# A change to a kernel

A Trainium2 kernel in Tile. Each change is traced through the code before it is run; then its result is given, and at the end why.

## The reference

~~~python
import numpy as np
import jax
import jax.numpy as jnp
def _softmax(x, axis=-1):
    return jax.nn.softmax(x, axis=axis)
def _gelu(x):
    return jax.nn.gelu(x, approximate=True)
def _silu(x):
    return jax.nn.silu(x)
def _sigmoid(x):
    return jax.nn.sigmoid(x)
def _layernorm(x, axis=-1, eps=1e-05):
    m = jnp.mean(x, axis=axis, keepdims=True)
    v = jnp.var(x, axis=axis, keepdims=True)
    return (x - m) / jnp.sqrt(v + eps)
def _scatter_add(tgt, idx, src, axis=0):
    return tgt.at[idx].add(src)
def _segment_sum(src, seg, n):
    return jax.ops.segment_sum(src, seg, n)
kernel_name = 'mk_sandwich_d1_jaxref_r8_67650f'
def setup_inputs(seed: int=0):
    np.random.seed(seed)
    _w = jnp.asarray
    def _L0_attn_setup():
        import jax, jax.numpy as jnp
        import numpy as np
        B, T, C = (4, 512, 256)
        key = jax.random.key(seed)
        k0, k1, k2, k3 = jax.random.split(key, 4)
        s = 0.02
        x = jax.random.normal(k0, (B, T, C), jnp.float32)
        W_act = jax.random.normal(k1, (C, 2 * C), jnp.float32) * s
        W_val = jax.random.normal(k2, (C, C), jnp.float32) * s
        W_rec = jax.random.normal(k3, (C, 2 * C), jnp.float32) * s
        return {'x': x, 'W_act': W_act, 'W_val': W_val, 'W_rec': W_rec}
    _L0_attn_in = _L0_attn_setup()
    def _L0_ffn_setup():
        import jax, jax.numpy as jnp
        import numpy as np
        B, S, H = (2, 64, 256)
        E, I, K = (64, 176, 6)
        NS = 2
        SH_I = I * NS
        key = jax.random.key(seed)
        ks = jax.random.split(key, 6)
        s = 0.02
        return {'hidden_states': jax.random.normal(ks[0], (B, S, H), jnp.float32), 'gate_w': jax.random.normal(ks[1], (E, H), jnp.float32) * s, 'experts_w1': jax.random.normal(ks[2], (E, I, H), jnp.float32) * s, 'experts_w2': jax.random.normal(ks[3], (E, H, I), jnp.float32) * s, 'shared_gate_up': jax.random.normal(ks[4], (2 * SH_I, H), jnp.float32) * s, 'shared_down': jax.random.normal(ks[5], (H, SH_I), jnp.float32) * s}
    _L0_ffn_in = _L0_ffn_setup()
    _d = {'L0_attn_x': _L0_attn_in['x'], 'L0_attn_W_act': _L0_attn_in['W_act'], 'L0_attn_W_val': _L0_attn_in['W_val'], 'L0_attn_W_rec': _L0_attn_in['W_rec'], 'L0_ffn_gate_w': _L0_ffn_in['gate_w'], 'L0_ffn_experts_w1': _L0_ffn_in['experts_w1'], 'L0_ffn_experts_w2': _L0_ffn_in['experts_w2'], 'L0_ffn_shared_gate_up': _L0_ffn_in['shared_gate_up'], 'L0_ffn_shared_down': _L0_ffn_in['shared_down']}
    _x0 = _d['L0_attn_x']
    _d['L0_attn_x'] = jax.random.normal(jax.random.fold_in(jax.random.key(seed), 1), (2, 512, 256), dtype=_x0.dtype)
    del _x0
    return _d
def reference(L0_attn_x, L0_attn_W_act, L0_attn_W_val, L0_attn_W_rec, L0_ffn_gate_w, L0_ffn_experts_w1, L0_ffn_experts_w2, L0_ffn_shared_gate_up, L0_ffn_shared_down):
    def _L0_attn_ref(x, W_act, W_val, W_rec):
        import jax, jax.numpy as jnp
        import numpy as np
        B, T, C = (4, 512, 256)
        Bx, Tx, Cx = x.shape
        shifted = jnp.concatenate([jnp.zeros_like(x[:, :1]), x[:, :-1]], axis=1)
        ct = jnp.concatenate([shifted, x], axis=-1)
        xv = jax.nn.sigmoid(jax.nn.relu(jnp.einsum('btk,ck->btc', ct, W_act)))
        z = xv.reshape(Bx, Tx, Cx // 2, 2)
        re, im = (z[..., 0], z[..., 1])
        mag = jnp.sqrt(re * re + im * im)
        m = jax.lax.cummax(mag, axis=1)
        re, im = (re / m, im / m)
        def cmul(a, b):
            ar, ai = a
            br, bi = b
            return (ar * br - ai * bi, ar * bi + ai * br)
        re_p, im_p = jax.lax.associative_scan(cmul, (re, im), axis=1)
        kv = jnp.stack([re_p, im_p], axis=-1).reshape(Bx, Tx, Cx)
        r = jax.nn.sigmoid(jax.nn.relu(jnp.einsum('btk,ck->btc', ct, W_rec)))
        return jnp.einsum('btk,ck->btc', kv, W_val) * r ** 4
    def _L0_ffn_ref(hidden_states, gate_w, experts_w1, experts_w2, shared_gate_up, shared_down):
        import jax, jax.numpy as jnp
        import numpy as np
        B, S, H = (2, 64, 256)
        E, I, K = (64, 176, 6)
        NS = 2
        SH_I = I * NS
        orig_shape = hidden_states.shape
        x = hidden_states.reshape(-1, orig_shape[-1])
        router_logits = x @ gate_w.T
        probs = jax.nn.softmax(router_logits, axis=-1)
        topk_w, topk_idx = jax.lax.top_k(probs, K)
        topk_w = topk_w / jnp.sum(topk_w, axis=-1, keepdims=True)
        combine = jnp.sum(jax.nn.one_hot(topk_idx, E, dtype=x.dtype) * topk_w[..., None], axis=1)
        h = jax.nn.silu(jnp.einsum('th,eih->tei', x, experts_w1))
        y = jnp.einsum('tei,ehi->teh', h, experts_w2)
        routed_out = jnp.einsum('teh,te->th', y, combine)
        gu = x @ shared_gate_up.T
        g, u = jnp.split(gu, 2, axis=-1)
        shared_out = jax.nn.silu(g) * u @ shared_down.T
        return (routed_out + shared_out).reshape(orig_shape)
    x = L0_attn_x
    x = x + _layernorm(_L0_attn_ref(_layernorm(x, axis=-1), L0_attn_W_act, L0_attn_W_val, L0_attn_W_rec), axis=-1)
    x = x + _layernorm(_L0_ffn_ref(_layernorm(x, axis=-1), L0_ffn_gate_w, L0_ffn_experts_w1, L0_ffn_experts_w2, L0_ffn_shared_gate_up, L0_ffn_shared_down), axis=-1)
    return x
_drawn_inputs = setup_inputs
def setup_inputs(seed=0):
    import zlib
    import numpy as np
    out = dict(_drawn_inputs(seed))
    spreads = {}
    factors = {}
    for name, (base, spread) in spreads.items():
        noise = np.random.default_rng([zlib.crc32(name.encode()), seed]).standard_normal(out[name].shape)
        drawn = base * np.exp(spread * noise) if base else spread * noise
        out[name] = jnp.asarray(drawn.astype(out[name].dtype))
    for name, factor in factors.items():
        out[name] = (out[name] * factor).astype(out[name].dtype)
    return out
~~~

## The kernel

This version passes the check below. Parts that the changes do not touch are left out, as marked.

~~~python
from contextlib import ExitStack
from itertools import cycle
import concourse.bass as bass
import concourse.tile as tile
from concourse import mybir
from concourse.bass import ts
from concourse.masks import make_identity
from concourse._compat import with_exitstack
F32 = mybir.dt.float32
BF16 = mybir.dt.bfloat16
I32 = mybir.dt.int32
U32 = mybir.dt.uint32
AF = mybir.ActivationFunctionType
ALU = mybir.AluOpType
AX = mybir.AxisListType
P = 128
B, T, C = 2, 512, 256
NT = B * T
NTT = NT // P
TPB = T // P
KC = C // P
E, I, TOPK = 64, 176, 6
IB = I - P
SH = 352
EPS = 1e-5
SH_CHUNKS = [(0, 128), (128, 128), (256, 96)]
CAP = NT
NOV = NT * TOPK // P
FLOAT = 1
G = 2
NG = E // G
DEST = C + E
ROW = DEST + E
WROW = 2 * I + C
HALF = P // 2
SEL = 131072.0
MAGIC = 12582912.0
NEG = -3.0e38
GONE = -3.3e38
FAR = 1048576.0
ORDERED = {mybir.EngineType.PE, mybir.EngineType.DVE, mybir.EngineType.Activation, mybir.EngineType.SP}
BEHIND = mybir.DependencyInfo(mybir.DependencyClass.NoSync, mybir.DependencyReason.DATA)
SYNC = mybir.DependencyInfo(mybir.DependencyClass.Sync, mybir.DependencyReason.DATA)
@with_exitstack
def block_kernel(ctx: ExitStack, tc, x, w_act, w_rec, w_val, gate, wa, wb, wb_one, sh_gu, sh_dn, out):
    nc = tc.nc
    const = ctx.enter_context(tc.tile_pool(name="const", bufs=1))
    data = ctx.enter_context(tc.tile_pool(name="data", bufs=1))
    stat = ctx.enter_context(tc.tile_pool(name="stat", bufs=4))
    FIRST, SECOND = 11, 8
    PAIR = G * WROW + C
    wpool = ctx.enter_context(tc.tile_pool(name="wpool", bufs=FIRST))
    arena = data.tile([P, SECOND * PAIR], F32, name="arena")
    carved = 0
    def carve(*shape):
        nonlocal carved
        size = 1
        for d in shape:
            size *= d
        assert carved + size <= SECOND * PAIR
        names = [f"d{i}" for i in range(len(shape))]
        t = arena[:, carved : carved + size].rearrange(
            f"p ({' '.join(names)}) -> p {' '.join(names)}", **dict(zip(names, shape))
        )
        carved += size
        return t
    dram = ctx.enter_context(tc.tile_pool(name="dram", bufs=1, space=bass.MemoryType.DRAM))
    ps = ctx.enter_context(tc.tile_pool(name="ps", bufs=6, space=bass.MemoryType.PSUM))
    mix_stack = ExitStack()
    work = mix_stack.enter_context(tc.tile_pool(name="work", bufs=2))
    mix = mix_stack.enter_context(tc.tile_pool(name="mix", bufs=1))
    x_sb = data.tile([P, NTT, C], F32, name="x_sb")
    w_act_sb = carve(4, C)
    w_rec_sb = carve(4, C)
    r4 = carve(NTT, C)
# ... lines 76 to 83 left out
    xnT = mix.tile([P, KC, B, T + 1], F32, name="xnT")
    w_val_sb = const.tile([P, 2, C], F32, name="w_val_sb")
    nc.sync.dma_start(w_val_sb, w_val.rearrange("r p c -> p r c"))
    gate_sb = const.tile([P, KC, E], F32, name="gate_sb")
    nc.sync.dma_start(gate_sb, gate.rearrange("(k p) e -> p k e", p=P))
    sh_gu_sb = const.tile([P, KC, 2 * SH], F32, name="sh_gu_sb")
    sh_dn_sb = carve(len(SH_CHUNKS), C)
    weights = {}
    def load_weights(g):
        n = g % (FIRST + SECOND)
        if n < FIRST:
            w = wpool.tile([P, PAIR], F32, tag="w", name="w_sb")
        else:
            w = arena[:, (n - FIRST) * PAIR : (n - FIRST + 1) * PAIR]
        wa_sb = w[:, : G * WROW].rearrange("p (g r) -> p g r", g=G)
        nc.sync.dma_start(wa_sb, wa[g * G : (g + 1) * G].rearrange("g p r -> p g r"))
        wb_sb = w[:HALF + IB, G * WROW :]
        nc.sync.dma_start(wb_sb, wb[g])
        weights[g] = (wa_sb, wb_sb)
    ident = const.tile([P, P], F32, name="ident")
    make_identity(nc, ident)
    eps_sb = const.tile([P, 1], F32, name="eps_sb")
    nc.gpsimd.memset(eps_sb, EPS)
    upper = const.tile([P, P], BF16, name="upper")
    nc.gpsimd.memset(upper, 1.0)
    nc.gpsimd.affine_select(
        out=upper, in_=upper, compare_op=ALU.is_ge, fill=0.0, base=0, pattern=[[1, P]],
        channel_multiplier=-1,
    )
    ones = const.tile([P, P], BF16, name="ones")
    nc.gpsimd.memset(ones, 1.0)
    big = const.tile([P, P], BF16, name="big")
    nc.gpsimd.memset(big, 0.0)
    nc.gpsimd.affine_select(
        out=big, in_=big, compare_op=ALU.not_equal, fill=SEL, base=0, pattern=[[-1, P]],
        channel_multiplier=1,
    )
    iota_i = carve(P).bitcast(I32)
    nc.gpsimd.iota(iota_i, pattern=[[1, P]], base=0, channel_multiplier=0)
    iota_f = const.tile([P, P], F32, name="iota_f")
    nc.gpsimd.tensor_copy(iota_f, iota_i)
    part_i = const.tile([P, 1], I32, name="part_i")
    nc.gpsimd.iota(part_i, pattern=[[0, 1]], base=0, channel_multiplier=1)
    part_f = const.tile([P, 1], F32, name="part_f")
    nc.gpsimd.tensor_copy(part_f, part_i)
    where = const.tile([P, NTT, 2], BF16, name="where")
    nc.gpsimd.tensor_scalar(where[:, :, 0], iota_f[:, :NTT], 1.0, None, ALU.add)
    nc.gpsimd.tensor_copy(where[:, :, 1], part_f.to_broadcast([P, NTT]))
    ecap = const.tile([P, E], BF16, name="ecap")
    nc.gpsimd.memset(ecap, 0.0)
    nc.gpsimd.tensor_scalar(ecap[0:1, :], iota_f[0:1, :E], float(CAP), None, ALU.mult)
    blank = const.tile([P, ROW], F32, name="blank")
    nc.gpsimd.memset(blank[:, :DEST], 0.0)
    nc.gpsimd.iota(blank[:, DEST:].bitcast(I32), pattern=[[0, E]], base=int(FAR), channel_multiplier=0)
    xs_d = dram.tile([E * CAP, ROW], F32, name="xs_d")
    xs_v = xs_d.rearrange("(e r) c -> r e c", e=E)
    for e in range(0, E, 16):
        nc.sync.dma_start(xs_v[:P, e : e + 16, :], blank.unsqueeze(1).to_broadcast([P, 16, ROW]))
    nc.sync.dma_start(sh_gu_sb, sh_gu.rearrange("(k p) j -> p k j", p=P))
    for j, (o, n) in enumerate(SH_CHUNKS):
        nc.sync.dma_start(sh_dn_sb[:n, j, :], sh_dn[o : o + n, :])
    tok_d = dram.tile([NT, ROW], F32, name="tok_d")
    tok_v = tok_d.rearrange("(i p) c -> p i c", p=P)
    for g in range(FIRST):
        load_weights(g)
    first_i = const.tile([P, NTT], I32, name="first_i")
    for i in range(NTT):
        nc.gpsimd.iota(
            first_i[:, i : i + 1],
            pattern=[[0, 1]],
            base=TOPK * i * P - 1,
            channel_multiplier=TOPK,
        )
    first_f = const.tile([P, NTT], F32, name="first_f")
    nc.gpsimd.tensor_copy(first_f, first_i)
    y_d = dram.tile([NT * TOPK, C], F32, name="y_d")
    y_sh = data.tile([P, NTT, C], F32, name="y_sh")
    order = ExitStack()
    order.enter_context(tc.manual_schedule(engines=ORDERED))
    def inverse_root(var, n, tag):
        r = stat.tile([P, n], F32, tag=tag, name=tag)
        nc.scalar.activation(r, var, AF.Ln, bias=eps_sb)
        nc.scalar.activation(r, r, AF.Exp, scale=-0.5)
        return r
    def logs():
        nc.scalar.preload_act_table_set("natural_log_exp_and_others")
    def measured(src, mv):
        st = stat.tile([P, 6], F32, tag="st", name="st")
        nc.vector.bn_stats(st, src)
        nc.vector.bn_aggr(mv, st)
    H = T // 2
    NPC = NT // H
    TPC = H // P
    nc.gpsimd.memset(xnT[:, :, :, 0:1], 0.0)
    zs = [mix.tile([P, 2, H + 1], F32, name=f"z{c}") for c in range(NPC)]
    mv1s, xns = {}, {}
    def norm_measure(c):
        mv = mv1s[c] = stat.tile([P, TPC, 2], F32, tag="mv", name="mv")
        for j in range(TPC):
            measured(x_sb[:, c * TPC + j, :], mv[:, j, :])
    def norm_apply(c):
        mv = mv1s.pop(c)
        rstd = inverse_root(mv[:, :, 1], TPC, "rstd2")
        xn = xns[c] = work.tile([P, TPC, C], F32, tag="xn", name="xn", bufs=NPC)
        for j in range(TPC):
            nc.vector.tensor_scalar(
                xn[:, j, :], x_sb[:, c * TPC + j, :], mv[:, j, 0:1], rstd[:, j : j + 1],
                ALU.subtract, ALU.mult,
            )
    def to_channels(c):
        b, u = divmod(c, 2)
        xn = xns.pop(c)
        pt = ps.tile([P, KC, H], F32, tag="ps", name="pt")
        for k in range(KC):
            for i in range(TPC):
                nc.tensor.transpose(pt[:, k, ts(i, P)], xn[:, i, ts(k, P)], ident)
        nc.scalar.copy(xnT[:, :, b, 1 + u * H : 1 + (u + 1) * H], pt)
    sqs, cms, rms = {}, {}, {}
    def project_z(c):
        b, u = divmod(c, 2)
        pz = ps.tile([P, 2, H], F32, tag="ps", name="pz")
# ... lines 205 to 215 left out
        sq = sqs[c] = mix.tile([P, 2, H], F32, tag="sq", name="sq", bufs=3)
        nc.scalar.activation(sq, zs[c][:, :, 1 : 1 + H], AF.Square)
    prs = {}
    def project_r(c):
        b, u = divmod(c, 2)
        pr = prs[c] = ps.tile([P, TPC, C], F32, tag="pr", name="pr", bufs=1)
# ... lines 222 to 231 left out
    def gate_sigmoid(c):
        pr = prs.pop(c)
        rr = r4[:, c * TPC : (c + 1) * TPC, :]
        nc.scalar.activation(rr, pr, AF.Sigmoid)
        nc.scalar.activation(rr, rr, AF.Square)
        nc.scalar.activation(rr, rr, AF.Square)
    def gate_logs(c):
        pr = prs.pop(c)
        rr = r4[:, c * TPC : (c + 1) * TPC, :]
        nc.scalar.activation(rr, pr, AF.Relu)
        yield
        nc.scalar.activation(rr, rr, AF.Exp, scale=-1.0)
        yield
        nc.scalar.activation(rr, rr, AF.Ln, bias=1.0)
        yield
        nc.scalar.activation(rr, rr, AF.Exp, scale=-4.0)
        yield
    class Turns:
        def __init__(self):
            self.clock, self.streams, self.last = 0.0, [], None
        def add(self, gen, ready=0.0, place=None, urgent=False):
            place = len(self.streams) if place is None else place
            self.streams.insert(place, [gen, self.clock + ready, None, urgent])
# ... lines 255 to 274 left out
    def spent(n):
        return 0.16 + n / 960
    def largest(c):
        sq = sqs[c]
        nc.vector.tensor_scalar(sq[:, 1, :], sq[:, 1, :], 0.25, None, ALU.max)
        yield spent(H / 2)
        nc.vector.scalar_tensor_tensor(sq[:, 0, :], sq[:, 0, :], 0.25, sq[:, 1, :], ALU.max, ALU.add)
        yield spent(H)
        cm = cms[c] = mix.tile([P, H], F32, tag="cm", name="cm", bufs=3)
        nc.vector.tensor_tensor_scan(
            cm, sq[:, 0, :], sq[:, 0, :], cms[c - 1][:, H - 1 :] if c % 2 else 0.0, ALU.max, ALU.max
        )
        yield spent(2 * H)
    def roots(c):
        sq, cm = sqs[c], cms[c]
        rm = rms[c] = mix.tile([P, H], F32, tag="rm", name="rm", bufs=2)
        nc.scalar.activation(sq[:, 1, :], cm, AF.Ln)
        nc.scalar.activation(rm, sq[:, 1, :], AF.Exp, scale=-0.5)
        nc.scalar.activation(sq[:, 1, :], rm, AF.Square)
    def divide(c):
        sq, cm, rm = sqs.pop(c), cms[c], rms.pop(c)
        nc.vector.scalar_tensor_tensor(sq[:, 0, :], sq[:, 1, :], -0.5, cm, ALU.mult, ALU.mult)
        yield spent(H)
        nc.vector.scalar_tensor_tensor(rm, sq[:, 0, :], 1.5, rm, ALU.add, ALU.mult)
        yield spent(H)
        zc = zs[c][:, :, 1 : 1 + H]
        nc.vector.scalar_tensor_tensor(
            zc, zc, 0.5, rm.unsqueeze(1).to_broadcast([P, 2, H]), ALU.max, ALU.mult
        )
        yield spent(2 * H)
    def times(dst, low):
        shape = list(dst.shape)
        m = mix.tile([P, 2 * H], F32, tag="m", name="m", bufs=2)
# ... lines 308 to 311 left out
        for u in range(2):
            h = m[:, u * H : u * H + 2 * size]
            if len(shape) == 3:
                h = h.rearrange("p (r n) -> p r n", r=2)
            else:
                h = h.rearrange("p (r n h) -> p r n h", r=2, n=shape[2])
            nc.vector.tensor_mul(h, dst, low[:, u : u + 1].to_broadcast(shape))
            halves.append(h)
        yield 2 * spent(2 * size) - 0.08
        nc.vector.tensor_sub(dst[:, 0], halves[0][:, 0], halves[1][:, 1])
        nc.vector.tensor_add(dst[:, 1], halves[0][:, 1], halves[1][:, 0])
        yield 2 * spent(size) - 0.08
    LEVELS = 3
    W = 1 << LEVELS
    def product(c):
        zc = zs[c]
        for k in range(LEVELS):
            h = 1 << k
            v = zc[:, :, 1 : 1 + H].rearrange("p r (n w) -> p r n w", w=2 * h)
            yield from times(v[:, :, :, 2 * h - 1], v[:, :, :, h - 1])
        if c % 2:
            yield from times(zc[:, :, W : W + 1], zc[:, :, 0:1])
        ends = zc[:, :, 1 : 1 + H].rearrange("p r (n w) -> p r n w", w=W)[:, :, :, W - 1]
        for k in range(H.bit_length() - 1 - LEVELS):
            h = 1 << k
            v = ends.rearrange("p r (n w h) -> p r n w h", w=2, h=h)
            yield from times(v[:, :, :, 1, :], v[:, :, :, 0, h - 1 : h])
        if not c % 2:
            nc.scalar.copy(zs[c + 1][:, :, 0:1], zc[:, :, H : H + 1])
        for k in reversed(range(LEVELS)):
            h = 1 << k
            o = 0 if c % 2 else 2 * h
            yield from times(zc[:, :, o + h : 1 + H : 2 * h], zc[:, :, o : 1 + H - h : 2 * h])
    def chain(*parts):
        for part in parts:
            yield from part
    def in_one_go(steps):
        for _ in steps:
            pass
    x2T = mix.tile([P, KC, NT], F32, name="x2T")
    hsh = carve(len(SH_CHUNKS), NT)
    tok = carve(NTT, ROW)
    sel = data.tile([P, NTT, E], BF16, name="sel")
    lg = data.tile([P, NTT, E + 10], F32, name="lg")
    nc.gpsimd.memset(lg[:, :, E : E + 2], NEG)
    none_sel = const.tile([P, E], BF16, name="none_sel")
    nc.gpsimd.memset(none_sel, 0.0)
    rank = data.tile([P, NTT, E], F32, name="rank")
    slot_i = data.tile([P, NTT, TOPK], I32, name="slot_i")
    shift = data.tile([P, NTT], F32, name="shift")
    idle = carve(448)[:1]
    cnt = ps.tile([P, E], F32, tag="cnt", name="cnt", bufs=1)
    scatters = []
    queue = []
    def in_turn(ins):
        if queue:
            tc.add_manual_dep(ins, queue[-1].name, BEHIND, reason="order on GpSimd")
        queue.append(ins)
    def values(t):
        c, j = divmod(t, TPC)
        pv = ps.tile([P, C], F32, tag="ps", name="pv")
        for ri in range(2):
            nc.tensor.matmul(
                pv, zs[c][:, ri, 1 + j * P : 1 + (j + 1) * P], w_val_sb[:, ri, :],
                start=(ri == 0), stop=(ri == 1),
            )
        return pv
    aside = {}
    passed = set()
    def behind(t, step):
        passed.add((t, step))
        for f in aside.pop((t, step), ()):
            f()
    def token_tile(t, pv):
        xt = x_sb[:, t, :]
        y = work.tile([P, C], F32, tag="y", name="y", bufs=4)
        nc.vector.scalar_tensor_tensor(y, r4[:, t, :], 0.0625, pv, ALU.max, ALU.mult)
        yield spent(C)
        mv = stat.tile([P, 2], F32, tag="mv_y", name="mv_y")
        st = stat.tile([P, 6], F32, tag="st", name="st")
        nc.vector.bn_stats(st, y)
        yield spent(C)
        nc.vector.bn_aggr(mv, st)
        rstd = inverse_root(mv[:, 1:2], 1, "rstd_y")
        behind(t, "A")
# ... lines 397 to 400 left out
        mv2 = stat.tile([P, 2], F32, tag="mv_x", name="mv_x")
        st = stat.tile([P, 6], F32, tag="st", name="st")
# ... lines 403 to 413 left out
        off = stat.tile([P, 1], F32, tag="off_x", name="off_x")
        nc.vector.scalar_tensor_tensor(off, mv2[:, 0:1], -1.0, rstd2, ALU.mult, ALU.mult)
        nc.scalar.activation(tok[:, t, :C], xt, AF.Identity, bias=off, scale=rstd2)
        pt = ps.tile([P, KC, P], F32, tag="ps", name="pt")
        for k in range(KC):
            nc.tensor.transpose(pt[:, k, :], tok[:, t, ts(k, P)], ident)
        yield spent(0)
        yield "wait", 1.2
        nc.scalar.copy(x2T[:, :, ts(t, P)], pt)
        pl = ps.tile([P, E], F32, tag="ps", name="pl")
        for k in range(KC):
            nc.tensor.matmul(
                pl, x2T[:, k, ts(t, P)], gate_sb[:, k, :], start=(k == 0), stop=(k == KC - 1)
            )
        behind(t, "P")
        yield "wait", 0.9
        lt = lg[:, t, :]
        nc.scalar.copy(lt[:, :E], pl)
        behind(t, "Q")
        yield "wait", 0.5
        yield lambda: t == 0 or (t - 1, "D") in passed
        nc.vector.max(lt[:, E + 2 :], lt[:, :E])
        yield spent(E)
        low = stat.tile([P, 1], F32, tag="low", name="low")
        nc.scalar.activation(low, lt[:, E + 2 : E + 3], AF.Copy, scale=-1.0)
        ex = work.tile([P, TOPK], F32, tag="ex", name="ex", bufs=2)
        tsum = stat.tile([P, 1], F32, tag="tsum", name="tsum")
        nc.scalar.activation(ex, lt[:, E + 2 : E + 8], AF.Exp, bias=low, accum_out=tsum)
        comb = tok[:, t, C:DEST]
        nc.scalar.activation(comb, lt[:, :E], AF.Exp, bias=low)
        nc.vector.memset(lt[:, E + 8 :], NEG)
        yield spent(0)
        rest = work.tile([P, E + 2], F32, tag="rest", name="rest", bufs=2)
        nc.vector.match_replace(rest, lt[:, E + 2 :], lt[:, : E + 2], GONE)
        yield spent(2 * E)
        nc.vector.tensor_scalar(sel[:, t, :], rest[:, :E], (NEG + GONE) / 2, None, ALU.is_lt)
        code = ps.tile([P, E], F32, tag="ps", name="code")
        nc.tensor.matmul(code, ones, ecap, start=True, stop=False)
        for j in range(t):
            nc.tensor.matmul(code, ones, sel[:, j, :], start=False, stop=False)
        nc.tensor.matmul(code, upper, sel[:, t, :], start=False, stop=False)
        nc.tensor.matmul(code, big, sel[:, t, :], start=False, stop=True)
        nc.tensor.matmul(cnt, ones, sel[:, t, :], start=(t == 0), stop=(t == NTT - 1))
        behind(t, "D")
        yield spent(E / 2)
        nc.vector.tensor_tensor_scan(
            tok[:, t, DEST:].bitcast(I32), sel[:, t, :], none_sel, first_f[:, t : t + 1], ALU.add, ALU.add
        )
        yield spent(2 * E)
        nc.vector.reciprocal(tsum, tsum)
        nc.scalar.activation(comb, comb, AF.Copy, scale=tsum)
        yield spent(0)
        yield "wait", 0.3
        slot = stat.tile([P, 8], F32, tag="slot", name="slot", bufs=2)
        nc.vector.max(slot, code)
        yield spent(E)
        nc.vector.tensor_scalar(slot_i[:, t, :], slot[:, :TOPK], -(SEL + 1.0), None, ALU.add)
        nc.scalar.copy(rank[:, t, :], code)
        for k in range(TOPK):
            ins = nc.gpsimd.indirect_dma_start(
                out=xs_d[:, :],
                out_offset=bass.IndirectOffsetOnAxis(ap=slot_i[:, t, k : k + 1].bitcast(U32), axis=0),
                in_=tok[:, t, :],
                in_offset=None,
            ).ins
            tc.declare_no_dep(ins, group="scatters", reason="slots are distinct")
            tc.add_to_no_dep_group("scatters", ins)
            scatters.append(ins)
            in_turn(ins)
            if t < NTT - TPC:
                in_turn(nc.gpsimd.memset(idle, 0.0).ins)
        behind(t, "Z")
        yield spent(0)
    ups = mix.tile([P, len(SH_CHUNKS), NT - H], F32, name="ups")
    pgus = {}
    def shared_up(c, j):
        o, n = SH_CHUNKS[j]
        pgu = pgus[c, j] = ps.tile([P, 2, H], F32, tag="ps", name="pgu")
        for u, off in enumerate((o, SH + o)):
            for k in range(KC):
                nc.tensor.matmul(
                    pgu[:n, u, :],
                    sh_gu_sb[:, k, off : off + n],
                    x2T[:, k, ts(c, H)],
                    start=(k == 0),
                    stop=(k == KC - 1),
                )
    def shared_keep(c, j):
        n, pgu = SH_CHUNKS[j][1], pgus.pop((c, j))
        nc.scalar.copy(hsh[:n, j, ts(c, H)], pgu[:n, 0, :])
        nc.scalar.copy(ups[:n, j, ts(c, H)], pgu[:n, 1, :])
    def shared_last(j):
        c, n, pgu = NPC - 1, SH_CHUNKS[j][1], pgus.pop((NPC - 1, j))
        nc.scalar.activation(hsh[:n, j, ts(c, H)], pgu[:n, 0, :], AF.Silu)
        nc.vector.tensor_mul(hsh[:n, j, ts(c, H)], hsh[:n, j, ts(c, H)], pgu[:n, 1, :])
    def shared_silu():
        for j, (o, n) in enumerate(SH_CHUNKS):
            nc.scalar.activation(hsh[:n, j, : NT - H], hsh[:n, j, : NT - H], AF.Silu)
    def shared_mul():
        for j, (o, n) in enumerate(SH_CHUNKS):
            for c in range(NPC - 1):
                nc.vector.tensor_mul(hsh[:n, j, ts(c, H)], hsh[:n, j, ts(c, H)], ups[:n, j, ts(c, H)])
# ... lines 516 to 552 left out
    def maxima():
        for c, ready in ((1, 1.5), (2, 2.0), (3, 25.0)):
            yield "wait", ready
            yield from largest(c)
            if c == 1:
                roots(c)
    def shared_down(c):
        psh = ps.tile([P, TPC, C], F32, tag="ps", name="psh")
        for u in range(TPC):
            for j, (o, n) in enumerate(SH_CHUNKS):
                nc.tensor.matmul(
                    psh[:, u, :],
                    hsh[:n, j, ts(c * TPC + u, P)],
                    sh_dn_sb[:n, j, :],
                    start=(j == 0),
                    stop=(j == len(SH_CHUNKS) - 1),
                )
        nc.scalar.copy(y_sh[:, c * TPC : (c + 1) * TPC, :], psh)
# ... lines 571 to 593 left out
    def first_rows():
        nc.sync.dma_start(tok_v[:, :TPB, :], tok[:, :TPB, :])
    def more_weights():
        for g in (FIRST, FIRST + 1):
            load_weights(g)
# ... lines 599 to 603 left out
    assert not aside
    nc.sync.dma_start(tok_v[:, TPB:, :], tok[:, TPB:, :])
    for j in range(len(SH_CHUNKS)):
        shared_up(NPC - 1, j)
# ... lines 608 to 614 left out
    moe = ctx.enter_context(tc.tile_pool(name="moe", bufs=1))
    hstack = ExitStack()
    hpool = hstack.enter_context(tc.tile_pool(name="hpool", bufs=2))
    cnt_sb = moe.tile([P, E], F32, name="cnt_sb")
    nc.vector.tensor_copy(cnt_sb, cnt)
    ext = moe.tile([P, E], F32, name="ext")
# ... lines 621 to 623 left out
    ovi = moe.tile([P, E], F32, name="ovi")
    nc.vector.tensor_tensor_scan(ovi, ext, ext, 0.0, ALU.add, ALU.max)
    base = moe.tile([P, E], F32, name="base")
    nc.vector.tensor_sub(base, ext, ovi)
    nc.vector.tensor_scalar(base, base, float(P), float(P), ALU.mult, ALU.add)
    total = moe.tile([P, 1], I32, name="total")
    nc.vector.tensor_scalar(total, ovi[:, E - 1 : E], -float(FLOAT), 0.0, ALU.add, ALU.max)
    ovr = moe.tile([P, E], F32, name="ovr")
    nc.vector.tensor_scalar(ovr, ovi, -float(FLOAT), None, ALU.add)
    off = moe.tile([P, E], F32, name="offr")
    nc.vector.tensor_scalar(off, base, float(FLOAT * P), None, ALU.add)
    def further(now, f):
        eid = stat.tile([P, 1], F32, tag="eid", name="eid")
        at = stat.tile([P, E], F32, tag="at", name="at")
        nc.vector.tensor_scalar(at, now, 0.0, None, ALU.is_le, ALU.add, accum_out=eid)
        nc.vector.tensor_scalar(eid, eid, float(E - 1), None, ALU.min)
        one = hpool.tile([P, E], F32, tag="one", name="one")
        nc.vector.tensor_scalar(one, iota_f[:, :E], eid, None, ALU.is_equal)
        ia = stat.tile([P, 1], I32, tag="ia", name="ia")
        nc.vector.scalar_tensor_tensor(ia, eid, float(P), part_f, ALU.mult, ALU.add)
        ib = stat.tile([P, 1], I32, tag="ib", name="ib")
        nc.vector.scalar_tensor_tensor(ib, eid, float(IB), part_f, ALU.mult, ALU.add)
        pick = hpool.tile([P, NTT, E], F32, tag="pick", name="pick", bufs=1)
        start = stat.tile([P, 1], F32, tag="start", name="start")
        nc.vector.tensor_mul(pick[:, 0, :], f, one)
        nc.vector.tensor_reduce(start, pick[:, 0, :], AX.X, ALU.add)
        nc.vector.scalar_tensor_tensor(start, eid, float(CAP), start, ALU.mult, ALU.add)
        nc.vector.tensor_mul(pick, rank, one.unsqueeze(1).to_broadcast([P, NTT, E]))
        at_slot = stat.tile([P, NTT], F32, tag="at_slot", name="at_slot")
        nc.vector.tensor_reduce(at_slot, pick, AX.X, ALU.add)
        nc.vector.tensor_scalar(at_slot, at_slot, start, -(SEL + 1.0), ALU.subtract, ALU.add)
        tab = ps.tile([P, 2], F32, tag="ps", name="tab")
        for i in range(NTT):
            place = hpool.tile([P, P], BF16, tag="place", name="place", bufs=NTT)
            nc.vector.tensor_scalar(place, iota_f, at_slot[:, i : i + 1], None, ALU.is_equal)
            nc.tensor.matmul(tab, place, where[:, i, :], start=(i == 0), stop=(i == NTT - 1))
        yield
        tab_sb = stat.tile([P, 2], F32, tag="tab_sb", name="tab_sb")
        nc.vector.tensor_copy(tab_sb, tab)
        row = stat.tile([P, 1], F32, tag="row", name="row")
        nc.vector.scalar_tensor_tensor(
            row, tab_sb[:, 0:1], float(P), tab_sb[:, 1:2], ALU.mult, ALU.add
        )
        none = stat.tile([P, 1], F32, tag="none", name="none")
        nc.vector.tensor_scalar(none, row, 1.0, FAR, ALU.is_lt, ALU.mult)
        src = stat.tile([P, 1], I32, tag="src", name="src")
        nc.vector.scalar_tensor_tensor(src, row, -float(P), none, ALU.add, ALU.add)
        wa_f = hpool.tile([P, WROW], F32, tag="wa_f", name="wa_f", bufs=1)
        nc.gpsimd.indirect_dma_start(
            out=wa_f,
            out_offset=None,
            in_=wa.rearrange("e p r -> (e p) r"),
            in_offset=bass.IndirectOffsetOnAxis(ap=ia.bitcast(U32), axis=0),
        )
        wb_f = hpool.tile([IB, C], F32, tag="wb_f", name="wb_f", bufs=1)
        nc.gpsimd.indirect_dma_start(
            out=wb_f,
            out_offset=None,
            in_=wb_one.rearrange("e p r -> (e p) r"),
            in_offset=bass.IndirectOffsetOnAxis(ap=ib[:IB].bitcast(U32), axis=0),
        )
        xg = hpool.tile([P, ROW], F32, tag="xg_f", name="xg_f", bufs=1)
        nc.gpsimd.tensor_copy(xg, blank)
        nc.gpsimd.indirect_dma_start(
            out=xg,
            out_offset=None,
            in_=tok_d[:, :],
            in_offset=bass.IndirectOffsetOnAxis(ap=src.bitcast(U32), axis=0),
            bounds_check=NT - 1,
            oob_is_err=False,
        )
        yield
        two = hpool.tile([P, E], F32, tag="two", name="two", bufs=1)
        nc.vector.tensor_mul(two, xg[:, C:DEST], one)
        wt = stat.tile([P, 1], F32, tag="wt", name="wt")
        nc.vector.tensor_reduce(wt, two, AX.X, ALU.add)
        nc.vector.tensor_mul(two, xg[:, DEST:].bitcast(I32), one)
        to = stat.tile([P, 1], F32, tag="to", name="to")
        nc.vector.tensor_reduce(to, two, AX.X, ALU.add)
        to_i = stat.tile([P, 1], I32, tag="to_i", name="to_i")
        nc.vector.tensor_copy(to_i, to)
        yield
        px = ps.tile([P, KC, P], F32, tag="ps", name="px")
        for k in range(KC):
            nc.tensor.transpose(px[:, k, :], xg[:, ts(k, P)], ident)
        xT = hpool.tile([P, KC, P], F32, tag="xT_f", name="xT_f", bufs=1)
        nc.vector.tensor_copy(xT, px)
        yield
        ph = ps.tile([P, I], F32, tag="ps", name="ph")
        for k in range(KC):
            nc.tensor.matmul(ph, xT[:, k, :], wa_f[:, ts(k, I)], start=(k == 0), stop=(k == KC - 1))
        h = hpool.tile([P, I], F32, tag="h_f", name="h_f", bufs=1)
        nc.scalar.activation(h, ph, AF.Silu)
        yield
        pt = ps.tile([P, 2, P], F32, tag="ps", name="pht")
        nc.tensor.transpose(pt[:, 0, :], h[:, :P], ident)
        nc.tensor.transpose(pt[:IB, 1, :], h[:, P:], ident)
        hT = hpool.tile([P, 2, P], F32, tag="hT_f", name="hT_f", bufs=1)
        nc.vector.tensor_copy(hT[:, 0, :], pt[:, 0, :])
        nc.vector.tensor_copy(hT[:IB, 1, :], pt[:IB, 1, :])
        yield
        py = ps.tile([P, C], F32, tag="ps", name="py")
        nc.tensor.matmul(py, hT[:, 0, :], wa_f[:, 2 * I :], start=True, stop=False)
        nc.tensor.matmul(py, hT[:IB, 1, :], wb_f, start=False, stop=True)
        y = hpool.tile([P, C], F32, tag="y_f", name="y_f", bufs=1)
        nc.scalar.activation(y, py, AF.Copy, scale=wt)
        collect(y, to_i)
        yield
    def after_scatters(ins):
        for w in scatters:
            tc.add_manual_dep(ins, w.name, SYNC, reason="reads what every scatter wrote")
    puts = []
    def collect(y, rows):
        ins = nc.gpsimd.indirect_dma_start(
            out=y_d[:, :],
            out_offset=bass.IndirectOffsetOnAxis(ap=rows.bitcast(U32), axis=0),
            in_=y,
            in_offset=None,
            bounds_check=TOPK * NT - 1,
            oob_is_err=False,
        ).ins
        tc.declare_no_dep(ins, group="puts", reason="rows of y_d are disjoint")
        tc.add_to_no_dep_group("puts", ins)
        puts.append(ins)
    def load(g):
        xg = hpool.tile([P, G, ROW], F32, tag="xg", name="xg", bufs=5)
        for q in range(0, G, 1 if g == 0 else G):
            u = 1 if g == 0 else G
            after_scatters(nc.sync.dma_start(xg[:, q : q + u, :], xs_v[:P, g * G + q : g * G + q + u, :]).ins)
        return xg
    def turn(xg, g):
        px = ps.tile([P, G, KC, P], F32, tag="pr", name="px", bufs=1)
        for q in range(G):
            for k in range(KC):
                nc.tensor.transpose(px[:, q, k, :], xg[:, q, ts(k, P)], ident)
        cols = hpool.tile([P, 2, G], F32, tag="cols", name="cols", bufs=12)
        flat = xg.rearrange("p q r -> p (q r)")
        for u, o in enumerate((C + g * G, DEST + g * G)):
            nc.vector.tensor_copy(cols[:, u, :].bitcast(I32), flat[:, o : o + ROW + 2 : ROW + 1].bitcast(I32))
        xT = hpool.tile([P, G, KC, P], F32, tag="xT", name="xT")
        nc.vector.tensor_copy(xT, px)
        return xT, cols
    h_tiles = [hpool.tile([P, (G + 1) * P], F32, tag=f"h{i}", name="h", bufs=1) for i in range(2)]
    for t in h_tiles:
        nc.gpsimd.memset(t[:, G * P :], 0.0)
    h_turns = cycle(h_tiles)
    def up(xT, w1s):
        ph = ps.tile([P, G, I], F32, tag="ps", name="ph")
        for q, w1 in enumerate(w1s):
            for k in range(KC):
                nc.tensor.matmul(
                    ph[:, q, :], xT[:, q, k, :], w1[:, ts(k, I)], start=(k == 0), stop=(k == KC - 1)
                )
        h = next(h_turns)
        nc.scalar.activation(h[:, : G * P].rearrange("p (q c) -> p q c", q=G), ph[:, :, :P], AF.Silu)
        nc.scalar.activation(
            h[:, G * P :].rearrange("p (q c) -> p q c", q=G)[:, :, :IB], ph[:, :, P:], AF.Silu
        )
        return h
    def turn_h(h):
        pt = ps.tile([P, G + 1, P], F32, tag="ps", name="pht")
        for q in range(G):
            nc.tensor.transpose(pt[:, q, :], h[:, ts(q, P)], ident)
        nc.tensor.transpose(pt[: HALF + IB, G, :], h[:, G * P : G * P + HALF + IB], ident)
        hT = hpool.tile([P, G + 1, P], F32, tag="hT", name="hT")
        nc.vector.tensor_copy(hT[:, :G, :], pt[:, :G, :])
        nc.vector.tensor_copy(hT[: HALF + IB, G, :], pt[: HALF + IB, G, :])
        return hT
    def down(hT, w2as, w2b, wts, rows):
        pys = []
        for q in range(G):
            py = ps.tile([P, C], F32, tag="ps", name="py")
            nc.tensor.matmul(py, hT[:, q, :], w2as[q], start=True, stop=False)
            pys.append(py)
        for q in range(G):
            lo = q * HALF
            nc.tensor.matmul(pys[q], hT[lo : lo + IB, G, :], w2b[lo : lo + IB, :], start=False, stop=True)
        y = hpool.tile([P, G, C], F32, tag="y", name="y", bufs=6)
        for q in range(G):
            nc.scalar.activation(y[:, q, :], pys[q], AF.Copy, scale=wts[q])
            collect(y[:, q, :], rows[q])
    floats = []
    for f in range(FLOAT):
        now, at = ovi, base
        if f:
            now = moe.tile([P, E], F32, tag="now", name="now")
            nc.vector.tensor_scalar(now, ovi, -float(f), None, ALU.add)
            at = moe.tile([P, E], F32, tag="off", name="off")
            nc.vector.tensor_scalar(at, base, float(f * P), None, ALU.add)
        floats.append(further(now, at))
        next(floats[f])
    def float_step(n):
        f, step = divmod(n - 3, 6)
        if 0 <= f < FLOAT:
            next(floats[f])
    def keep_warm(n):
        warm = ps.tile([P, C], F32, tag="ps", name="warm")
        for i in range(n):
            nc.tensor.matmul(warm, ident, x_sb[:, 0, :], start=(i == 0), stop=(i == n - 1))
    keep_warm(18)
    AHEAD = 4
    xgs, xTs, hs, hTs, cols = {}, {}, {}, {}, {}
    for g in range(AHEAD):
        xgs[g] = load(g)
    loaded = FIRST + SECOND
    for n in range(NG + 2):
        if n + AHEAD < NG:
            xgs[n + AHEAD] = load(n + AHEAD)
        if FIRST + 2 + n < FIRST + SECOND:
            load_weights(FIRST + 2 + n)
        if 0 <= n - 2 < NG:
            hTs[n - 2] = turn_h(hs.pop(n - 2))
        if n < NG:
            xTs[n], cols[n] = turn(xgs.pop(n), n)
        float_step(n)
        if 0 <= n - 1 < NG:
            wa_sb, wb_sb = weights[n - 1]
            hs[n - 1] = up(xTs.pop(n - 1), [wa_sb[:, q, : 2 * I] for q in range(G)])
        if 0 <= n - 2 < NG:
            m = n - 2
            wa_sb, wb_sb = weights[m]
            col = cols.pop(m)
            down(
                hTs.pop(m),
                [wa_sb[:, q, 2 * I :] for q in range(G)],
                wb_sb,
                [col[:, 0, q : q + 1] for q in range(G)],
                [col[:, 1, q : q + 1] for q in range(G)],
            )
            if m < NTT:
                nc.scalar.activation(x_sb[:, m, :], x_sb[:, m, :], AF.Identity, bias=shift[:, m : m + 1])
            if loaded < NG:
                load_weights(loaded)
                loaded += 1
    count = stat.tile([P, 1], I32, tag="count", name="count")
    keep_warm(14)
    nc.scalar.copy(count, total)
    left = nc.values_load(count[0:1, 0:1], min_val=0, max_val=NOV)
    with tc.For_i(0, left, 1):
        in_one_go(further(ovr, off))
        nc.vector.tensor_scalar(ovr, ovr, -1.0, None, ALU.add)
        nc.vector.tensor_scalar(off, off, float(P), None, ALU.add)
    hstack.close()
    tpool = ctx.enter_context(tc.tile_pool(name="tpool", bufs=3))
    y_v = y_d.rearrange("(i p k) c -> p i k c", k=TOPK, p=P)
    half = TOPK // 2
    yks, pos, mvs, rstds = {}, {}, {}, {}
    for i in range(NTT):
        yks[i] = tpool.tile([P, TOPK, C], F32, tag="yk", name="yk", bufs=NTT)
        for eng, o in ((nc.sync, 0), (nc.scalar if i < 4 else nc.sync, half)):
            ins = eng.dma_start(yks[i][:, o : o + half, :], y_v[:, i, o : o + half]).ins
            for w in puts:
                tc.add_manual_dep(ins, w.name, SYNC, reason="reads what every block wrote")
    nc.scalar.preload_act_table_set("sqrt_and_others")
    keep_warm(6)
    def total_up(i):
        yk = yks.pop(i)
        po = pos[i] = ps.tile([P, C], F32, tag="ps", name="po")
        nc.tensor.matmul(po, ident, y_sh[:, i, :], start=True, stop=False)
        pieces = [(0, half)] if i < NTT - 2 else [(k, k + 1) for k in range(half)]
        for o, u in pieces:
            nc.vector.tensor_add(yk[:, o:u, :], yk[:, o:u, :], yk[:, half + o : half + u, :])
        for k in range(half):
            nc.tensor.matmul(po, ident, yk[:, k, :], start=False, stop=(k == half - 1))
    def measure(i):
        mv = mvs[i] = stat.tile([P, 2], F32, tag="mv_o", name="mv_o")
        st = stat.tile([P, 6], F32, tag="st", name="st")
        nc.vector.bn_stats(st, pos[i])
        nc.vector.bn_aggr(mv, st)
        rstd = rstds[i] = stat.tile([P, 1], F32, tag="rstd_o", name="rstd_o")
        nc.scalar.activation(rstd, mv[:, 1:2], AF.Sqrt, bias=eps_sb)
    def put_out(i):
        po, mv, rstd = pos.pop(i), mvs.pop(i), rstds.pop(i)
        nc.vector.reciprocal(rstd, rstd)
        o_sb = tpool.tile([P, C], F32, tag="o_sb", name="o_sb", bufs=4)
        if i < NTT - 2:
            shift = stat.tile([P, 1], F32, tag="shift", name="shift")
            nc.vector.scalar_tensor_tensor(shift, mv[:, 0:1], -1.0, rstd, ALU.mult, ALU.mult)
            nc.scalar.activation(o_sb, po, AF.Identity, bias=shift, scale=rstd)
            nc.gpsimd.tensor_add(o_sb, o_sb, x_sb[:, i, :])
        else:
            nc.vector.tensor_scalar(o_sb, po, mv[:, 0:1], rstd, ALU.subtract, ALU.mult)
            nc.vector.tensor_add(o_sb, o_sb, x_sb[:, i, :])
        b, t0 = i // TPB, (i % TPB) * P
        nc.sync.dma_start(out[b, t0 : t0 + P, :], o_sb)
    for i in range(NTT + 1):
        if i < NTT:
# ... lines 911 to 917 left out
def kernel(**inputs):
# ... lines 919 to 940 left out
    args = [
        nc.dram_tensor(k, v.shape, mybir.dt.from_np(v.dtype), kind="ExternalInput").ap()
        for k, v in arrays.items()
    ]
    args.append(nc.dram_tensor("out", (B, T, C), F32, kind="ExternalOutput").ap())
# ... lines 946 to 950 left out
~~~

## The check

Each version is built for the chip and then run in the instruction-level simulator with its race detector on. The run must end, and the outputs must be finite and agree with the reference within bounds. A version can fail by a data race, a semaphore race, a deadlock, NaN or inf, wrong values, a read of memory that it has not written, or a refusal by the build. The simulator fills memory that was never written with NaN and refuses most reads of bytes that still belong to an earlier tile. Tile gives a tile its slot at its first write; tiles of one tag take their slots in the order in which the code first writes them, while other ready work may be reordered; a deadlock over slots is found when the kernel is built. The race detector takes semaphore waits and drains, with what follows from them, as order. Queue order serves between TensorE's matmuls and transposes, except in the row-tile case below; on another engine it does not order a compute instruction's write after an earlier compute instruction's read, whatever the distance. It also counts as data races, when nothing orders them, two engines on one PSUM bank and 32-partition quadrant, reads included; two matmuls from different row tiles of one tiling mode into one bank and quadrant; and two Pool instructions in which different Q7 cores both read or both write the same 16 partitions, the cores being counted from each operand's start partition. A wait on an engine's compute instruction covers its earlier compute instructions. Most reads of SBUF or PSUM bytes last written under another tensor's name are refused, padding included.

## Change 1, to the kernel above

~~~diff
--- before.py
+++ after.py
@@ -10,6 +10,7 @@
 BF16 = mybir.dt.bfloat16
 I32 = mybir.dt.int32
 U32 = mybir.dt.uint32
+U8 = mybir.dt.uint8
 AF = mybir.ActivationFunctionType
 ALU = mybir.AluOpType
 AX = mybir.AxisListType
@@ -30,7 +31,8 @@
 G = 2
 NG = E // G
 DEST = C + E
-ROW = DEST + E
+COUNTS = DEST + 1
+ROW = COUNTS + E // 4
 WROW = 2 * I + C
 HALF = P // 2
 SEL = 131072.0
@@ -133,8 +135,10 @@
     nc.gpsimd.memset(ecap, 0.0)
     nc.gpsimd.tensor_scalar(ecap[0:1, :], iota_f[0:1, :E], float(CAP), None, ALU.mult)
     blank = const.tile([P, ROW], F32, name="blank")
-    nc.gpsimd.memset(blank[:, :DEST], 0.0)
-    nc.gpsimd.iota(blank[:, DEST:].bitcast(I32), pattern=[[0, E]], base=int(FAR), channel_multiplier=0)
+    nc.gpsimd.memset(blank, 0.0)
+    nc.gpsimd.iota(
+        blank[:, DEST:COUNTS].bitcast(I32), pattern=[[0, 1]], base=int(FAR), channel_multiplier=0
+    )
     xs_d = dram.tile([E * CAP, ROW], F32, name="xs_d")
     xs_v = xs_d.rearrange("(e r) c -> r e c", e=E)
     for e in range(0, E, 16):
@@ -146,16 +150,6 @@
     tok_v = tok_d.rearrange("(i p) c -> p i c", p=P)
     for g in range(FIRST):
         load_weights(g)
-    first_i = const.tile([P, NTT], I32, name="first_i")
-    for i in range(NTT):
-        nc.gpsimd.iota(
-            first_i[:, i : i + 1],
-            pattern=[[0, 1]],
-            base=TOPK * i * P - 1,
-            channel_multiplier=TOPK,
-        )
-    first_f = const.tile([P, NTT], F32, name="first_f")
-    nc.gpsimd.tensor_copy(first_f, first_i)
     y_d = dram.tile([NT * TOPK, C], F32, name="y_d")
     y_sh = data.tile([P, NTT, C], F32, name="y_sh")
     order = ExitStack()
@@ -351,6 +345,10 @@
     x2T = mix.tile([P, KC, NT], F32, name="x2T")
     hsh = carve(len(SH_CHUNKS), NT)
     tok = carve(NTT, ROW)
+    nc.gpsimd.iota(
+        tok[:, :, DEST:COUNTS].bitcast(I32), pattern=[[TOPK * P, NTT], [0, 1]], base=-1,
+        channel_multiplier=TOPK,
+    )
     sel = data.tile([P, NTT, E], BF16, name="sel")
     lg = data.tile([P, NTT, E + 10], F32, name="lg")
     nc.gpsimd.memset(lg[:, :, E : E + 2], NEG)
@@ -457,7 +455,7 @@
         behind(t, "D")
         yield spent(E / 2)
         nc.vector.tensor_tensor_scan(
-            tok[:, t, DEST:].bitcast(I32), sel[:, t, :], none_sel, first_f[:, t : t + 1], ALU.add, ALU.add
+            tok[:, t, COUNTS:].bitcast(U8), sel[:, t, :], none_sel, 0.0, ALU.add, ALU.add
         )
         yield spent(2 * E)
         nc.vector.reciprocal(tsum, tsum)
@@ -697,11 +695,11 @@
         nc.vector.tensor_mul(two, xg[:, C:DEST], one)
         wt = stat.tile([P, 1], F32, tag="wt", name="wt")
         nc.vector.tensor_reduce(wt, two, AX.X, ALU.add)
-        nc.vector.tensor_mul(two, xg[:, DEST:].bitcast(I32), one)
+        nc.vector.tensor_mul(two, xg[:, COUNTS:].bitcast(U8), one)
         to = stat.tile([P, 1], F32, tag="to", name="to")
         nc.vector.tensor_reduce(to, two, AX.X, ALU.add)
         to_i = stat.tile([P, 1], I32, tag="to_i", name="to_i")
-        nc.vector.tensor_copy(to_i, to)
+        nc.vector.tensor_add(to_i, to, xg[:, DEST:COUNTS].bitcast(I32))
         yield
         px = ps.tile([P, KC, P], F32, tag="ps", name="px")
         for k in range(KC):
@@ -758,8 +756,11 @@
                 nc.tensor.transpose(px[:, q, k, :], xg[:, q, ts(k, P)], ident)
         cols = hpool.tile([P, 2, G], F32, tag="cols", name="cols", bufs=12)
         flat = xg.rearrange("p q r -> p (q r)")
-        for u, o in enumerate((C + g * G, DEST + g * G)):
-            nc.vector.tensor_copy(cols[:, u, :].bitcast(I32), flat[:, o : o + ROW + 2 : ROW + 1].bitcast(I32))
+        o = C + g * G
+        nc.vector.tensor_copy(cols[:, 0, :], flat[:, o : o + ROW + 2 : ROW + 1])
+        o = 4 * COUNTS + g * G
+        counts = flat.bitcast(U8)[:, o : o + 4 * ROW + 2 : 4 * ROW + 1]
+        nc.vector.tensor_add(cols[:, 1, :].bitcast(I32), counts, xg[:, :, DEST].bitcast(I32))
         xT = hpool.tile([P, G, KC, P], F32, tag="xT", name="xT")
         nc.vector.tensor_copy(xT, px)
         return xT, cols
~~~

### Trace

1. The hunks, in order.
- `U8` is added as a name.
- `COUNTS = DEST + 1` = 321 and `ROW = COUNTS + E // 4` = 337 (was 384). This resizes `blank`, `xs_d`, `tok_d`, `tok`, tags `xg` and `xg_f`.
- `blank`: one Pool memset over the whole row, then an iota of FAR into word 320.
- `first_i`, `first_f` and their Pool instructions are removed.
- A new Pool iota writes word 320 of each of the 8 rows of `tok` in `arena`.
- The scan in `token_tile` writes `tok[:, t, 321:337]` as 64 uint8, seeded with 0.0.
- `further`: the counts are read as uint8, and `to_i` becomes `to` plus word 320 as int32.
- `turn`: `cols[:, 0, :]` is an fp32 copy; `cols[:, 1, :]` is a uint8 count plus an int32 base.

2. Row layout. Words 0–255 hold the token, 256–319 the weights, 320 the base, 321–336 the counts: 16 words = 64 bytes = E counts. A row is 1348 bytes. `tok` starts at a whole fp32 word of `arena`, so the int32 view is 4-byte aligned. The Trainium skill's page "SBUF — State Buffer" asks an operand to start at a multiple of its element size and lets a 1-byte dtype start anywhere, so both views are legal. Every resized buffer shrinks, and `assert carved + size <= SECOND * PAIR` gains 8·47 = 376 words of room.

3. Does the new iota give the old base? Old: `base=TOPK * i * P - 1`, multiplier 6, so 768i − 1 + 6p. New: `pattern=[[TOPK * P, NTT], [0, 1]]`, `base=-1`, multiplier 6, on an output of shape [128, 8, 1]. Tile 0, partition 0: −1. Tile 3, partition 5: 2304 − 1 + 30 = 2333. Tile 7, partition 127: 5376 − 1 + 762 = 6137. These equal the old values. The output steps 337 words, inside the partition's row of `arena`.

4. Who else touches those bytes of `tok`? `carve` advances `carved` by each size, so `tok` is disjoint from `w_act_sb`, `r4`, `iota_i`, `hsh` and `idle`. The iota writes under the name `arena`, and the scatters (`in_=tok[:, t, :]`) and the stores to `tok_v` read under that name. All 337 words have a writer before the scatter: the `activation` into `tok[:, t, :C]`, the one into `comb`, the iota, and the scan. The iota is traced before `token_tile` runs, so Tile records the read-after-write on the tile and emits the wait. Weight loads into `arena` start at g = `FIRST` = 11, in `more_weights` and later; their call site is left out. They write slices of the same tile, and Tile orders each after the earlier traced readers of those bytes.

5. Pool neighbours of the new instructions. On `blank`, the memset covers word 320 and the iota overwrites it: a write after a write on one tile, traced in that order. Both start at partition 0 and span 128, so core k writes partitions 16k to 16k+15 in each. The Trainium skill's page "GPSIMD Engine Reference" warns about a Pool instruction reading partitions that a different core wrote; here the core-to-partition map is identical in both. The `tok` iota also starts at partition 0 with 128 partitions. Its neighbours, the memsets of `xnT`, `lg` and `none_sel`, write other tiles.

6. Removed block. The waits lost are Pool iota to Pool copy, and Pool copy to the scan's scalar read of `first_f`. Could the scan's wait on Pool have covered another Pool write? The scan still reads `none_sel`, a later Pool write, with its own tracked dependency. Other Pool products (`ones`, `upper`, `big`, `ecap`, `iota_f`) are tiles whose readers each carry a dependency. No printed line names `first_f` any more.

7. The scan. `sel[:, t, :]` and `none_sel` are bf16 [128, 64]; the output view is uint8 [128, 64]. The running sum from 0.0 is the inclusive count of chosen experts, 0 to 6, exact in uint8. At a chosen expert it is 1 to 6, so base + count runs over 6·token + 0 to 5: rows 0–5 for token 0, rows 6138–6143 for token 1023, within `bounds_check=TOPK * NT - 1` = 6143. The destination is SBUF, where the narrow-write rule of PSUM does not apply. The Trainium skill does not say which output dtypes the builder admits for the scan. The engine computes in fp32 and converts at the write.

8. `turn`, weights. `flat` has 2·337 = 674 words. The slice `o : o + 339 : 338` with o = 256 + 2g gives two elements, o and o + 338. For g = 0: 256 and 594 = 337 + 257, experts 0 and 1. For g = 31: 318 and 656 = 337 + 319, experts 62 and 63; the stop is 657 ≤ 674. An fp32 copy of a finite weight keeps its value, and blank rows give 0.0.

9. `turn`, counts. The byte view has 2696 elements; o = 1284 + 2g, step 1349, stop o + 1350. For g = 0: bytes 1284 and 2633 = 1348 + 1284 + 1. For g = 15: 1314 and 2663 = 1348 + 1284 + 31. For g = 31: 1346 and 2695 = 1348 + 1284 + 63, stop 2696, exactly the length. Each slice holds two elements. `xg[:, :, DEST]` is [128, 2] with step 337 words; the bitcast keeps the element width, so steps stay as they are. Both inputs start at partition 0, the same quadrant.

10. Is the mixed add exact? The Trainium skill's page "VectorE: DVE Perf Modes" states that integer operands are converted to fp32 and are exact below 2^24. The largest real sum is 6143. A blank row gives 0 + 1048576 = 2^20, above the bound, and `oob_is_err=False` drops it. `collect` reads `col[:, 1, q : q + 1]` as U32, the int32 bits just written.

11. `further`. `two` is 64 counts times the one-hot `one`; the reduce picks the count of expert `eid`; `to_i` adds word 320. Rows skipped by the gather keep `tensor_copy(xg, blank)`, so count 0 and base FAR, dropped as in step 10. Gathered rows come from `tok_d`, whose full 337 words are stored by the two DMAs into `tok_v`.

12. Can the new bits surface as NaN? Word 320 of token 0 is −1, bits 0xFFFFFFFF, a NaN pattern when read as fp32. Its movers are DMAs, which copy bytes; its compute readers use `.bitcast(I32)`. The transposes read words 0–255, the weight reads 256–319. The one fp32 compute copy of a whole row is `tensor_copy(xg, blank)`, where word 320 is 0x00100000, a finite subnormal; the Trainium skill does not say whether Pool's copy preserves it. A flush would send blank rows to row 0 of `y_d`. That word pattern and that copy are untouched by the diff apart from the width. The pattern −1 is a residual risk only if a whole-row DMA is tested as fp32, which the printed lines do not decide.

13. Weighing. Indices, bounds, initialisation and ordering close on printed lines. The riskiest new access is the byte-strided read `counts` in `turn`, closed by the slice stop 2696 matching the view's length at g = 31. What remains possible is a builder refusal of the uint8 scan output or mixed-dtype add, then a NaN report on the −1 word; neither follows from the printed code. The version is expected to pass.

Verdict before the run: it passes the check (chance of passing: 66 in 100).

### Result

The version produced NaN or inf.

~~~text
NonfiniteError: arena_67 has 1 nan elements, 0.0023182492581602376%
~~~

## Trying a fix

Step 12 named this risk. `arena_67` is the `arena` tile behind `tok`; one NaN at 0.002318% means 43136 = 128·337 elements, the scatter source `tok[:, 0, :]`. The one NaN is token 0's −1 in word 320. The stored base must be nonnegative, with the −1 moved to both readers.

~~~diff
--- before.py
+++ after.py
@@ -347,5 +347,5 @@
     tok = carve(NTT, ROW)
     nc.gpsimd.iota(
-        tok[:, :, DEST:COUNTS].bitcast(I32), pattern=[[TOPK * P, NTT], [0, 1]], base=-1,
+        tok[:, :, DEST:COUNTS].bitcast(I32), pattern=[[TOPK * P, NTT], [0, 1]], base=0,
         channel_multiplier=TOPK,
     )
@@ -700,5 +700,7 @@
         nc.vector.tensor_reduce(to, two, AX.X, ALU.add)
         to_i = stat.tile([P, 1], I32, tag="to_i", name="to_i")
-        nc.vector.tensor_add(to_i, to, xg[:, DEST:COUNTS].bitcast(I32))
+        nc.vector.scalar_tensor_tensor(
+            to_i, to, -1.0, xg[:, DEST:COUNTS].bitcast(I32), ALU.add, ALU.add
+        )
         yield
         px = ps.tile([P, KC, P], F32, tag="ps", name="px")
@@ -761,5 +763,7 @@
         o = 4 * COUNTS + g * G
         counts = flat.bitcast(U8)[:, o : o + 4 * ROW + 2 : 4 * ROW + 1]
-        nc.vector.tensor_add(cols[:, 1, :].bitcast(I32), counts, xg[:, :, DEST].bitcast(I32))
+        nc.vector.scalar_tensor_tensor(
+            cols[:, 1, :].bitcast(I32), counts, -1.0, xg[:, :, DEST].bitcast(I32), ALU.add, ALU.add
+        )
         xT = hpool.tile([P, G, KC, P], F32, tag="xT", name="xT")
         nc.vector.tensor_copy(xT, px)
~~~

Stored bases now run from 0 to 6138, whose fp32 patterns are zero or finite subnormals; four count bytes of at most 6 are finite too. Each reader forms count − 1 + base, again 0 to 6143 and exact in fp32. A blank row gives 1048575, still above `bounds_check`. No buffer or instruction is added. The remaining risk is how `scalar_tensor_tensor` takes its mixed uint8 and int32 inputs, or a later fault hidden behind the first scatter. Chance of passing: 86 in 100.

The patched version passed the check.

The run confirms that no NaN pattern or later fault remained and that the mixed uint8 and int32 inputs are accepted; the patched version was not run on a chip. The patch removes the reported pattern, gives up no part of the change and adds no order. It only quiets the check: the readers use the word as an integer in both versions and form the same row numbers for real rows, while blank rows are dropped in both. "The stored base must be nonnegative" is too strong: it need only avoid NaN and inf patterns, as an fp32 −1.0 would if both readers took the word as fp32.

## Why change 1 failed

The rule is inferred from the message and its element count: an int32 word counts as NaN when its bits do so in the fp32 view that a DMA reads. In the passing kernel the word was base plus inclusive count, so token 0 got −1 only for experts before its first chosen one; likely its choosing expert 0 protected it. By the code, a chip would only move the word and read it through `.bitcast(I32)`.

The trace in hindsight. Step 12 found the word and its pattern, then let it go: "The pattern −1 is a residual risk only if a whole-row DMA is tested as fp32, which the printed lines do not decide." The printed code gave the rest: step 3 computed −1 for tile 0, partition 0 regardless of input, `arena` is declared `F32`, and `in_=tok[:, t, :]` has no bitcast. The trace did not compare this with the old scan, where −1 appeared only if token 0 skipped expert 0; the change made a data-dependent pattern certain. Step 13 should have ranked it first, above the builder refusal.

The counts in steps 2, 3, 8 and 9 hold. The uint8 scan output and the subnormal FAR word in `tensor_copy(xg, blank)` remain in the patched version and did not fail the simulator. The mixed-dtype `tensor_add` was built in the failing version; the patched version puts `scalar_tensor_tensor` with the same mixed inputs in its place in `turn`, and that passed.

To carry over. When a change stores int32 values through a bitcast into an fp32 tile that a DMA moves under its fp32 view, compute the range of the values stored and look for NaN or inf bit patterns in it: a −1 is a NaN pattern, and the simulator reports it even if compute reads it only as an integer.
